# Rescheduling of the feed-forward weight preparation (ternarising, bias folding, value-buffer clears) and of early normalisation and rounding work across the first chunk

A Trainium2 kernel in raw Bass, reviewed for correctness before it was run.

## The reference

~~~python
import numpy as np
import jax
import jax.numpy as jnp
def _softmax(x, axis=-1):
    return jax.nn.softmax(x, axis=axis)
def _gelu(x):
    return jax.nn.gelu(x, approximate=True)
def _silu(x):
    return jax.nn.silu(x)
def _sigmoid(x):
    return jax.nn.sigmoid(x)
def _layernorm(x, axis=-1, eps=1e-05):
    m = jnp.mean(x, axis=axis, keepdims=True)
    v = jnp.var(x, axis=axis, keepdims=True)
    return (x - m) / jnp.sqrt(v + eps)
def _scatter_add(tgt, idx, src, axis=0):
    return tgt.at[idx].add(src)
def _segment_sum(src, seg, n):
    return jax.ops.segment_sum(src, seg, n)
kernel_name = 'mk_seq_preln_d1_jaxref_r4_fe9ed5'
def setup_inputs(seed: int=0):
    np.random.seed(seed)
    _w = jnp.asarray
    def _L0_attn_setup():
        import jax, jax.numpy as jnp
        import numpy as np
        MODEL_DIM = 256
        NUM_HEADS = 16
        HEAD_DIM = MODEL_DIM // NUM_HEADS
        WINDOW_SIZE = 64
        BATCH = 1
        SEQ_LEN = 1024
        def local_causal_bias(seq_len, window_size, dtype):
            i = jnp.arange(seq_len)[:, None]
            j = jnp.arange(seq_len)[None, :]
            allowed = (j <= i) & (j > i - window_size)
            neg_inf = jnp.array(-jnp.inf, dtype=dtype)
            return jnp.where(allowed, jnp.array(0.0, dtype=dtype), neg_inf)
        key = jax.random.key(seed)
        k_h, k_q, k_k, k_v, k_o = jax.random.split(key, 5)
        s = 1.0 / np.sqrt(MODEL_DIM)
        hidden = jax.random.normal(k_h, (BATCH, SEQ_LEN, MODEL_DIM), dtype=jnp.float32)
        Wq = jax.random.normal(k_q, (MODEL_DIM, MODEL_DIM), dtype=jnp.float32) * s
        Wk = jax.random.normal(k_k, (MODEL_DIM, MODEL_DIM), dtype=jnp.float32) * s
        Wv = jax.random.normal(k_v, (MODEL_DIM, MODEL_DIM), dtype=jnp.float32) * s
        Wo = jax.random.normal(k_o, (MODEL_DIM, MODEL_DIM), dtype=jnp.float32) * s
        return {'hidden': hidden, 'Wq': Wq, 'Wk': Wk, 'Wv': Wv, 'Wo': Wo}
    _L0_attn_in = _L0_attn_setup()
    def _L0_ffn_setup():
        import jax, jax.numpy as jnp
        import numpy as np
        EPS = 1e-05
        def _quantize(W):
            gamma = jnp.mean(jnp.abs(W))
            return jnp.clip(jnp.round(W / (gamma + EPS)), -1.0, 1.0)
        key = jax.random.key(seed)
        k_x, k_w1, k_b1, k_w2, k_b2 = jax.random.split(key, 5)
        n_embd = 256
        d_ff = 4 * n_embd
        B, S = (4, 1024)
        bound1 = 1.0 / np.sqrt(n_embd)
        bound2 = 1.0 / np.sqrt(d_ff)
        x = jax.random.normal(k_x, (B, S, n_embd), dtype=jnp.float32)
        W1 = jax.random.uniform(k_w1, (d_ff, n_embd), jnp.float32, -bound1, bound1)
        b1 = jax.random.uniform(k_b1, (d_ff,), jnp.float32, -bound1, bound1)
        W2 = jax.random.uniform(k_w2, (n_embd, d_ff), jnp.float32, -bound2, bound2)
        b2 = jax.random.uniform(k_b2, (n_embd,), jnp.float32, -bound2, bound2)
        return {'x': x, 'W1': W1, 'b1': b1, 'W2': W2, 'b2': b2}
    _L0_ffn_in = _L0_ffn_setup()
    _d = {'L0_attn_hidden': _L0_attn_in['hidden'], 'L0_attn_Wq': _L0_attn_in['Wq'], 'L0_attn_Wk': _L0_attn_in['Wk'], 'L0_attn_Wv': _L0_attn_in['Wv'], 'L0_attn_Wo': _L0_attn_in['Wo'], 'L0_ffn_W1': _L0_ffn_in['W1'], 'L0_ffn_b1': _L0_ffn_in['b1'], 'L0_ffn_W2': _L0_ffn_in['W2'], 'L0_ffn_b2': _L0_ffn_in['b2']}
    _x0 = _d['L0_attn_hidden']
    _d['L0_attn_hidden'] = jax.random.normal(jax.random.fold_in(jax.random.key(seed), 1), (4, 2048, 256), dtype=_x0.dtype)
    del _x0
    return _d
def reference(L0_attn_hidden, L0_attn_Wq, L0_attn_Wk, L0_attn_Wv, L0_attn_Wo, L0_ffn_W1, L0_ffn_b1, L0_ffn_W2, L0_ffn_b2):
    def _L0_attn_ref(hidden, Wq, Wk, Wv, Wo):
        import jax, jax.numpy as jnp
        import numpy as np
        MODEL_DIM = 256
        NUM_HEADS = 16
        HEAD_DIM = MODEL_DIM // NUM_HEADS
        WINDOW_SIZE = 64
        BATCH = 1
        SEQ_LEN = 1024
        def local_causal_bias(seq_len, window_size, dtype):
            i = jnp.arange(seq_len)[:, None]
            j = jnp.arange(seq_len)[None, :]
            allowed = (j <= i) & (j > i - window_size)
            neg_inf = jnp.array(-jnp.inf, dtype=dtype)
            return jnp.where(allowed, jnp.array(0.0, dtype=dtype), neg_inf)
        B, S, D = hidden.shape
        def proj(x, W):
            y = jnp.einsum('bsd,ed->bse', x, W)
            return y.reshape(B, S, NUM_HEADS, HEAD_DIM).transpose(0, 2, 1, 3)
        q = proj(hidden, Wq)
        k = proj(hidden, Wk)
        v = proj(hidden, Wv)
        scale = 1.0 / np.sqrt(HEAD_DIM)
        bias = local_causal_bias(S, WINDOW_SIZE, hidden.dtype)
        scores = jnp.einsum('bhqd,bhkd->bhqk', q, k) * scale + bias
        attn = jax.nn.softmax(scores, axis=-1)
        out = jnp.einsum('bhqk,bhkd->bhqd', attn, v)
        out = out.transpose(0, 2, 1, 3).reshape(B, S, D)
        return jnp.einsum('bsd,ed->bse', out, Wo)
    def _L0_ffn_ref(x, W1, b1, W2, b2):
        import jax, jax.numpy as jnp
        import numpy as np
        EPS = 1e-05
        def _quantize(W):
            gamma = jnp.mean(jnp.abs(W))
            return jnp.clip(jnp.round(W / (gamma + EPS)), -1.0, 1.0)
        Wq1 = _quantize(W1)
        Wq2 = _quantize(W2)
        h = jax.nn.relu(jnp.einsum('bsd,fd->bsf', x, Wq1) + b1)
        out = jnp.einsum('bsf,df->bsd', h, Wq2) + b2
        return out
    x = L0_attn_hidden
    x = x + _L0_attn_ref(_layernorm(x, axis=-1), L0_attn_Wq, L0_attn_Wk, L0_attn_Wv, L0_attn_Wo)
    x = x + _L0_ffn_ref(_layernorm(x, axis=-1), L0_ffn_W1, L0_ffn_b1, L0_ffn_W2, L0_ffn_b2)
    return x
_drawn_inputs = setup_inputs
def setup_inputs(seed=0):
    import zlib
    import numpy as np
    out = dict(_drawn_inputs(seed))
    spreads = {}
    factors = {'L0_ffn_b1': 22.137, 'L0_ffn_b2': 64.0}
    for name, (base, spread) in spreads.items():
        noise = np.random.default_rng([zlib.crc32(name.encode()), seed]).standard_normal(out[name].shape)
        drawn = base * np.exp(spread * noise) if base else spread * noise
        out[name] = jnp.asarray(drawn.astype(out[name].dtype))
    for name, factor in factors.items():
        out[name] = (out[name] * factor).astype(out[name].dtype)
    return out
~~~

## The kernel before

This version passed the check below.

Parts that the change does not touch are left out, as marked.

~~~python
import concourse.bass as bass
from concourse import mybir
from contextlib import ExitStack
TOK, D, F = 8192, 256, 1024
CH = 512
NCH = TOK // CH
PER_BATCH = 2048 // CH
NQ = NCH * 16
NEG = -1e30
NX = 6
PARTS = ((0, 0), (1, 0), (0, 1))
WS = 256.0
A_T, A_Q, A_K, A_V = (1, 2), (4, 14), (5, 15), (10, 11)
A_STATS, A_RSTD, A_NORM = (-23, -22), -18, (-14, -12)
Q_DMA, K_DMA, V_DMA, A_CARRY = (7, 17), (6, 16), 13, 1
C_WO, C_STATS, C_RSTD, C_NORM = (7, 12), (8, 14), (10, 16), (10, 16)
C_T, C_F, C_Y = (11, 17), (13, 19), (18, 25)
OUT_DMA, X_DMA = (21, 28), 31
PV_LAG, O_ADD, O_SPLIT0, O_SPLIT1 = 8, 9, 16, 9
ROUNDED = (0, 1, 3, 8, 9, 11, 12, 13, 15)
L_MAX, L_EXP, L_INV, L_NORM, L_TURN, L_PART = 0, 1, 2, 2, 3, 4
NP = 3
W_ABS, W_TERNARY = (-4, -3, 1, 3), 5
SLOTS = range(-44, NQ + 48)
def by_gpsimd(n):
    return n < 16 or n % 16 in ROUNDED
def rounded(n):
    return sum(not by_gpsimd(q) for q in range(n + 1))
def chunk_at(n, pos, first):
    c, r = divmod(n - pos, 16)
    c += first
    return c if r == 0 and 0 <= c < NCH else None
def stage_a(n, pos):
    return chunk_at(n, pos, 1)
def norm_at(n, pos):
    c = stage_a(n, pos)
    return 2 if stage_a(n - 7, pos) == 2 else None if c == 2 else c
def spread(n, pos, soonest):
    c = stage_a(n, pos)
    return 0 if n == soonest - 16 else c or None
def stage_c(n, pos):
    return chunk_at(n, pos, -1)
def group_at(n, lag):
    g, r = divmod(n - lag, 4)
    return g if r == 0 and 0 <= g < 4 * NCH else None
def values_at(n, lag):
    return 0 if n == lag + 2 else group_at(n, lag) or None
def _turns():
    pos = {("C", "wo0"): C_WO[0], ("C", "wo1"): C_WO[1]}
    for h in range(2):
        pos["C", f"t{h}"] = C_T[h]
        pos["C", f"y{h}"] = C_Y[h]
        for f in range(4):
            pos["C", f"f{h}{f}"] = C_F[h] + f
    for i, p in enumerate((A_T[0], A_T[1], A_Q[0], A_K[0], A_V[0], A_V[1], A_Q[1], A_K[1])):
        pos["A", i] = p
    order = [(16 * (c + (1 if stage == "C" else -1)) + p, stage == "A", i, stage, c, name)
             for c in range(NCH) for i, ((stage, name), p) in enumerate(pos.items())]
    turn, holder, nxt = {}, {}, 0
    for slot, _, _, stage, c, name in sorted(order):
        nxt = nxt + 1 if slot >= W_TERNARY + 16 else (nxt + 1) % 2
        bank = 4 + nxt % 4
        if stage == "A" and c == 0 and 2 <= name < 6:
            bank = name - 2
        turn[stage, c, name] = bank, holder.get(bank)
        holder[bank] = stage, c, name
    names = [key[1:] for key in turn if key[0] == "C"]
    split = [key for key in names if key[1][0] in "tf"]
    return turn, {key: i for i, key in enumerate(names)}, {key: i for i, key in enumerate(split)}
TURN, USE, SPLIT = _turns()
def build(nc, x_d, wq_d, wk_d, wv_d, wo_d, w1_d, b1_d, w2_d, b2_d, identf_d, mask_d, maskf_d, out_d):
    f32, f16, b16 = mybir.dt.float32, mybir.dt.float16, mybir.dt.bfloat16
    ALU, ACT, AX = mybir.AluOpType, mybir.ActivationFunctionType, mybir.AxisListType
    x_t = x_d.rearrange("b s d -> (b s) d").rearrange("(c t p) d -> c p t d", p=128, t=4)
    out_t = out_d.rearrange("b s d -> (b s) d").rearrange("(c t p) d -> c p t d", p=128, t=4)
    with ExitStack() as ctx:
        def sb(name, shape, dt):
            return ctx.enter_context(nc.sbuf_tensor(name, shape, dt))
        def sem(name):
            return ctx.enter_context(nc.semaphore(name))
# ... lines 81 to 132 left out
        banks = [ctx.enter_context(nc.psum_tensor(f"ps{i}", [128, 512], f32)) for i in range(8)]
        sbank, pvbank, cbank = banks[0:3], banks[3], banks[6:8]
        d_x = [sem(f"d_x{i}") for i in range(NX)]
        d_xb, d_id, d_m, d_b = sem("d_xb"), sem("d_id"), sem("d_m"), sem("d_b")
# ... lines 137 to 141 left out
        s_sc, s_pv, s_a, s_c = sem("s_sc"), sem("s_pv"), sem("s_a"), sem("s_c")
        s_wp, s_tp, s_gt, s_fp = sem("s_wp"), sem("s_tp"), sem("s_gt"), sem("s_fp")
        s_mx, s_rd, s_tr = sem("s_mx"), sem("s_rd"), sem("s_tr")
        s_alo, s_cdv, s_osum, s_olo1 = sem("s_alo"), sem("s_cdv"), sem("s_osum"), sem("s_olo1")
# ... lines 146 to 148 left out
        s_xn0 = sem("s_xn0")
        s_gs, s_thr, s_tb, s_td = sem("s_gs"), sem("s_thr"), sem("s_tb"), sem("s_td")
        s_fe = sem("s_fe")
        s_ex, s_hi, s_ahi, s_chi = sem("s_ex"), sem("s_hi"), sem("s_ahi"), sem("s_chi")
        s_oc, s_ohi, s_whi, s_abs, s_mask = sem("s_oc"), sem("s_ohi"), sem("s_whi"), sem("s_abs"), sem("s_mask")
        s_nm, s_lo, s_powA, s_rsA, s_powC, s_rsC = (
            sem("s_nm"), sem("s_lo"), sem("s_powA"), sem("s_rsA"), sem("s_powC"), sem("s_rsC"))
        s_car, s_oh0, s_olo0, s_hp = sem("s_car"), sem("s_oh0"), sem("s_olo0"), sem("s_hp")
        s_bz, s_bh, s_bias, s_zq, s_zv = sem("s_bz"), sem("s_bh"), sem("s_bias"), sem("s_zq"), sem("s_zv")
        nat = {n: xs[2 + i // 2][:, 2 * (i % 2):2 * (i % 2) + 2, :] for i, n in enumerate("qkvo")}
        n1, n2 = (vb[2][:, 2 * i:2 * i + 2].rearrange("p m a b c d e -> p (m a b c d e)").bitcast(f32) for i in range(2))
        junk = [hT[i // 2][:, 4 * (i % 2):4 * (i % 2) + 4, :].rearrange("p a b -> p (a b)") for i in range(4)]
        n1, n2 = n1.rearrange("p (a b) -> p a b", b=256), n2.rearrange("p (a b) -> p a b", b=1024)
        below = oT[1][:, :, :].rearrange("p a b -> p (a b)").bitcast(f32)
        def a_bank(c, w):
            return banks[TURN["A", c, w - 8 * c][0]]
        def c_bank(c, name):
            return banks[TURN["C", c, name][0]]
        def place_k(e, c, t):
            e.wait_ge(s_alo, 8 * c + 4 + 4 * t)
            if c >= 1:
                e.wait_ge(s_car, 2 * (c - 1) + t + 1)
            else:
                e.wait_ge(s_zq, 1)
            for g in (2 * t, 2 * t + 1):
                if c >= 1:
# ... lines 175 to 179 left out
        def place_q(e, c, t, heads):
            e.wait_ge(s_alo, 8 * c + 3 + 4 * t)
            if c >= 1:
                e.wait_ge(s_sc, 16 * (c - 1) + 8 * t + 8)
            else:
                e.wait_ge(s_zq, 1)
            for v in range(2):
# ... lines 187 to 192 left out
        def _(e):
            def place_v(c, m):
# ... lines 195 to 199 left out
                for h in range(4):
                    src = vd[32 * m:32 * m + 32, :, :, :, h, :].rearrange("p t g v d -> p (t g v) d")
                    dst = vb[b][32 * h:32 * h + 32, m, :, :, :, h, :].rearrange("p t g v d -> p (t g v) d")
                    e.dma_start(dst, src).then_inc(d_v[b], 16)
            def store(c, u):
                e.wait_ge(s_cdv, USE[c, f"y{u}"] + 1)
# ... lines 206 to 240 left out
        def _(e):
# ... lines 242 to 248 left out
            def carry(c):
                for t in range(2):
# ... lines 251 to 254 left out
                    e.tensor_copy(kst[c % 2][t][:, :, 0:64], kst[1 - c % 2][t][:, :, CH:]).then_inc(s_car, 1)
            def clear_values(b, m):
                ins = e.memset(vb[b][:, m].rearrange("p a b c d e -> p (a b c d e)").bitcast(f32), 0.0)
                if m == 3:
                    ins.then_inc(s_zv, 1)
            def biases():
                e.wait_ge(d_b, 64)
                e.tensor_copy(bp[:, :], bt[:, :]).then_inc(s_bh, 1)
# ... lines 263 to 281 left out
                e.tensor_tensor(p3, p3, rden[n % 4][:, :].unsqueeze(2).to_broadcast([128, 4, 96]),
                                ALU.mult).then_inc(s_nm, 1)
            def o_split(c):
                e.wait_ge(s_osum, 4 * c + 2)
                if c >= 1:
                    e.wait_ge(s_c, USE[c - 1, "wo1"] + 1)
                e.tensor_copy(oT[0][:, 0, :], osum[:, 0, :]).then_inc(s_oh0, 1)
                e.wait_ge(s_oh0, c + 1)
                e.tensor_tensor(oT[1][:, 0, :], osum[:, 0, :], oT[0][:, 0, :], ALU.subtract).then_inc(s_olo0, 1)
            def low(n):
                g = n // 4
                o = slice(384 * (n % 4), 384 * (n % 4) + 384)
                if by_gpsimd(n):
                    e.wait_ge(s_tr, n + 1)
                    if g >= 2:
                        e.wait_ge(s_pv, g - 1)
                    e.tensor_copy(th[g % 2][:, o], pt[n % 3][:, :]).then_inc(s_hp, 1)
                    e.wait_ge(s_hp, n + 1 - rounded(n))
                else:
                    e.wait_ge(s_hi, rounded(n))
                    if g >= 2:
                        e.wait_ge(s_pv, g - 1)
                e.tensor_tensor(tl[g % 2][:, o], pt[n % 3][:, :], th[g % 2][:, o], ALU.subtract).then_inc(s_lo, 1)
            for n in SLOTS:
                if n == SLOTS[0]:
                    clear_keys_and_queries()
                    e.wait_ge(s_const, 1)
                if n == -16:
                    e.wait_ge(s_xnA, 2)
                    for m in range(4):
                        clear_values(0, m)
                if n == -9:
                    biases()
                    for m in range(4):
                        clear_values(1, m)
                for h in range(2):
                    c = stage_c(n, C_RSTD[h])
                    if c is not None:
                        rstd_c(2 * c + h)
                c = norm_at(n, A_RSTD)
                if c is not None:
                    rstd_a(c)
                c = stage_a(n, A_CARRY)
                if c is not None and c >= 1:
                    carry(c)
                if n in (24, 25, 26, 27):
                    e.wait_ge(s_td, 8)
                    clear_values(2, n - 24)
                if 0 <= n - L_PART < NQ:
                    low(n - L_PART)
                if 0 <= n - L_NORM < NQ:
                    norm(n - L_NORM)
                gg = group_at(n, O_SPLIT0)
                if gg is not None and gg % 4 == 1:
                    o_split(gg // 4)
        @block.scalar
        def _(e):
            def load_x(c):
                e.dma_start(xs[c % NX][:, :, :], x_t[c]).then_inc(d_x[c % NX], 16)
            def masks():
                e.wait_ge(d_id, 16)
                e.activation(identb[:, :], identf[:, :], ACT.Copy)
                e.wait_ge(d_m, 32)
                e.activation(mask[:, :].rearrange("p (u j k) -> p u j k", j=2, k=32),
                             pr[0][:, :].rearrange("p (u j k) -> p u j k", j=3, k=32)[:, :, 0:3:2, :], ACT.Copy)
                e.activation(maskf[:, :], pr[1][:, :], ACT.Copy).then_inc(s_mask, 1)
            def weights(ws):
                for w in ws:
                    n, t = "qkvo"[w // 2], w % 2
                    e.wait_ge(s_wp, w + 1)
                    e.activation(wT[n][0][:, t, :], banks[4 + w % 4][:, 0:256], ACT.Copy,
                                 scale=WS * (0.25 if n == "q" else 1.0)).then_inc(s_whi, 1)
            def magnitudes(j):
                e.wait_ge(d_w["1" if j < 2 else "2"], 16)
                w = (n1 if j < 2 else n2).rearrange("p a b -> p (a b)")[:, 1024 * (j % 2):1024 * (j % 2) + 1024]
                e.activation(junk[j], w, ACT.Abs, accum_out=gpart[:, j // 2, j % 2:j % 2 + 1]).then_inc(s_abs, 1)
            def fold_w1(j):
                cols = slice(512 * (j % 2), 512 * (j % 2) + 512)
                dst = (w1T[:, 0, cols], w1L[:, cols], w1T[:, 1, cols])[j // 2]
                e.wait_ge(s_fp, (1, 2, 3, 4, 6, 6)[j])
                e.activation(dst, cbank[j % 2][:, :], ACT.Copy).then_inc(s_fe, 1)
            def exps(n):
                p, r, m, bank = pr[n % NP], rsum[n % 4], negm[n % 4], sbank[n % 3]
                e.wait_ge(s_mx, n + 1)
                if n >= NP:
                    e.wait_ge(s_tr, n - NP + 1)
                if n >= 4:
                    e.wait_ge(s_rd, n - 3)
                for u in range(4):
                    ins = e.activation(p[:, 96 * u:96 * u + 96], bank[:, 96 * u:96 * u + 96], ACT.Exp,
                                       bias=m[:, u:u + 1], accum_out=r[:, u:u + 1])
                ins.then_inc(s_ex, 1)
            def high(n):
# ... lines 375 to 378 left out
                e.activation(th[g % 2][:, 384 * (n % 4):384 * (n % 4) + 384], pt[n % 3][:, :],
                             ACT.Copy).then_inc(s_hi, 1)
            def a_norm(c, u):
                e.wait_ge(s_rsA, c + 1)
                if c >= 1:
                    e.wait_ge(s_a, 8 * (c - 1) + 2)
                for t in (2 * u, 2 * u + 1):
                    ins = e.activation(xnA[:, t, :], xs[c % NX][:, t, :], ACT.Identity,
                                       bias=shiftA[c % 2][:, t:t + 1], scale=rstdA[c % 2][:, t:t + 1])
                ins.then_inc(s_xnA, 1 if c else 2)
            def c_norm(c, u):
                h = 2 * c + u
# ... lines 391 to 397 left out
            def o_high(c):
                e.wait_ge(s_osum, 4 * c + 4)
                if c >= 1:
                    e.wait_ge(s_c, USE[c - 1, "wo1"] + 1)
                e.activation(oT[0][:, 1, :], osum[:, 1, :], ACT.Copy).then_inc(s_ohi, 1)
            def a_t(c, k):
                w = 8 * c + k
                e.wait_ge(s_a, w + 1)
                e.activation(xTA[0][:, k, :], a_bank(c, w)[:, :], ACT.Copy).then_inc(s_ahi, 1)
            def a_q(c, t):
                w = 8 * c + 2 + 4 * t
                e.wait_ge(s_a, w + 1)
                if c >= 1:
                    e.wait_ge(d_q[t], 128 * c)
                e.activation(qst[t][:, 0, :], a_bank(c, w)[:, :], ACT.Copy, scale=1 / WS).then_inc(s_ahi, 1)
            def a_k(c, t):
                w = 8 * c + 3 + 4 * t
                e.wait_ge(s_a, w + 1)
                if c >= 2:
                    e.wait_ge(s_car, 2 * (c - 2) + t + 1)
                    for g in (2 * t, 2 * t + 1):
                        e.wait_ge(d_k[g], 16 * (c - 1))
                e.activation(kst[c % 2][t][:, 0, 64:], a_bank(c, w)[:, :], ACT.Copy, scale=1 / WS).then_inc(s_ahi, 1)
            def a_v(c, u):
                w = 8 * c + 4 + u
# ... lines 423 to 425 left out
                e.activation(vd[:, 2 * u:2 * u + 2, :, 0].rearrange("p t g h d -> p (t g) (h d)"),
                             a_bank(c, w)[:, :].rearrange("p (a b) -> p a b", b=64), ACT.Copy, scale=1 / WS).then_inc(s_ahi, 1)
            def o_copy(gg):
                c, g = gg // 4, gg % 4
# ... lines 430 to 432 left out
                e.activation(osum[64 * (g % 2):64 * (g % 2) + 64, g // 2, :], pvbank[64:128, :],
                             ACT.Copy).then_inc(s_oc, 1)
            def c_t(c, h):
                e.wait_ge(s_c, USE[c, f"t{h}"] + 1)
                e.activation(xTC[0][:, :, :].rearrange("p a b -> p (a b)"), c_bank(c, f"t{h}")[:, :],
                             ACT.Copy).then_inc(s_chi, 1)
            def c_f(c, h, f):
                e.wait_ge(s_c, USE[c, f"f{h}{f}"] + 1)
                e.activation(hT[0][:, 2 * f:2 * f + 2, :].rearrange("p a b -> p (a b)"), c_bank(c, f"f{h}{f}")[:, :],
                             ACT.Relu).then_inc(s_chi, 1)
            for n in SLOTS:
# ... lines 444 to 450 left out
                    load_x(2)
                if n == -6:
                    weights(range(6, 8))
                    masks()
                if n == A_K[0] + 2 - 16:
                    place_q(e, 0, 0, range(2, 4))
                    place_k(e, 0, 0)
                if n in (3, 9, 15):
                    e.wait_ge(s_wlo, 8)
                    load_x((n + 15) // 6)
                if n in W_ABS:
                    magnitudes(W_ABS.index(n))
                if 0 <= n - W_TERNARY - 9 < 6:
                    fold_w1(n - W_TERNARY - 9)
                c = stage_c(n, X_DMA)
                if c is not None and c + NX < NCH:
                    e.wait_ge(d_out[c % 2], 32 * (c // 2 + 1))
                    load_x(c + NX)
                if 0 <= n - L_PART < NQ and not by_gpsimd(n - L_PART):
                    high(n - L_PART)
                gg = values_at(n, PV_LAG + 1)
                if gg is not None:
                    o_copy(gg)
                for h in range(2):
                    c = stage_c(n, C_T[h] + 1)
                    if c is not None:
                        c_t(c, h)
                    for f in range(4):
                        c = stage_c(n, C_F[h] + f + 1)
                        if c is not None:
                            c_f(c, h, f)
                for t in range(2):
                    c = stage_a(n, A_T[t] + 1)
                    if c is not None:
                        a_t(c, t)
                    c = stage_a(n, A_Q[t] + 1)
                    if c is not None:
                        a_q(c, t)
                    c = stage_a(n, A_K[t] + 1)
                    if c is not None:
                        a_k(c, t)
                    c = stage_a(n, A_V[t] + 1)
                    if c is not None:
                        a_v(c, t)
                if 0 <= n - L_EXP < NQ:
                    exps(n - L_EXP)
                for u in range(2):
# ... lines 498 to 500 left out
                    c = norm_at(n, A_NORM[u])
                    if c is not None and (c, u) != (0, 1):
                        a_norm(c, u)
                gg = group_at(n, O_SPLIT1)
# ... lines 505 to 507 left out
        def _(e):
# ... lines 509 to 524 left out
            def weights(ws):
                for w in ws:
                    n, t, bank = "qkvo"[w // 2], w % 2, banks[4 + w % 4]
                    hi, lo, src = wT[n][0][:, t, :], wT[n][1][:, t, :], bank[:, 0:256]
                    e.wait_ge(s_whi, w + 1)
                    e.scalar_tensor_tensor(out=lo, in0=src, scalar=WS * (0.25 if n == "q" else 1.0), in1=hi,
                                           op0=ALU.mult, op1=ALU.subtract).then_inc(s_wlo, 1)
            def bias_low():
                e.wait_ge(s_bh, 1)
                e.tensor_tensor(bp[32:64, :], bt[32:64, :], bp[32:64, :], ALU.subtract).then_inc(s_bias, 1)
            def sums():
                e.wait_ge(s_abs, 4)
                e.tensor_reduce(gsum[:, :], gpart[:, :, :], AX.X, ALU.add).then_inc(s_gs, 1)
            def thresholds():
                e.wait_ge(s_gt, 1)
                e.tensor_scalar(thr[:, :], cbank[0][:, 0:2], 1.0 / (D * F), 1e-5, ALU.mult, ALU.add).then_inc(s_thr, 1)
                e.wait_ge(s_thr, 1)
                e.tensor_scalar(nthr[:, :], thr[:, :], -0.5, None, ALU.mult).then_inc(s_thr, 1)
                e.wait_ge(s_thr, 2)
                e.tensor_scalar(thr[:, :], thr[:, :], 0.5, None, ALU.mult).then_inc(s_thr, 1)
                e.wait_ge(s_thr, 3)
            def ternary(j):
                bank, k = cbank[(j + 1) % 2], j // 4
                if j < 4:
                    dst = w1T[:, j // 2, (j % 2) * 512:(j % 2) * 512 + 512]
                else:
                    dst = w2T[:, 2 * (j - 4):2 * (j - 4) + 2, :].rearrange("p a b -> p (a b)")
                e.wait_ge(s_tp, j + 1)
                if j:
                    e.wait_ge(s_td, j)
                e.tensor_scalar(below[:, :], bank[:, :], nthr[:, k:k + 1], None, ALU.is_lt).then_inc(s_tb, 1)
                e.wait_ge(s_tb, j + 1)
                e.scalar_tensor_tensor(out=dst, in0=bank[:, :], scalar=thr[:, k:k + 1], in1=below[:, :],
                                       op0=ALU.is_gt, op1=ALU.subtract).then_inc(s_td, 1)
            def biggest(n):
                e.wait_ge(s_sc, n + 1)
# ... lines 561 to 618 left out
            def o_add(gg):
                g = gg % 4
                dst = osum[64 * (g % 2):64 * (g % 2) + 64, g // 2, :]
                e.wait_ge(s_oc, gg + 1)
                e.tensor_tensor(dst, pvbank[0:64, :], dst, ALU.add).then_inc(s_osum, 1)
            def o_low(c):
                e.wait_ge(s_ohi, c + 1)
                e.tensor_tensor(oT[1][:, 1, :], osum[:, 1, :], oT[0][:, 1, :], ALU.subtract).then_inc(s_olo1, 1)
            def residual(c, u, name):
                x2 = xs[c % NX][:, 2 * u:2 * u + 2, :].rearrange("p a b -> p (a b)")
                e.wait_ge(s_c, USE[c, name] + 1)
                e.scalar_tensor_tensor(out=x2, in0=c_bank(c, name)[:, :], scalar=1 / WS if name[0] == "w" else 1.0,
                                       in1=x2, op0=ALU.mult, op1=ALU.add).then_inc(s_cdv, 1)
            def c_stats(c, u):
# ... lines 633 to 650 left out
            def c_f(c, h, f):
                hi, lo = (hT[p][:, 2 * f:2 * f + 2, :].rearrange("p a b -> p (a b)") for p in range(2))
                e.wait_ge(s_chi, SPLIT[c, f"f{h}{f}"] + 1)
                e.scalar_tensor_tensor(out=lo, in0=c_bank(c, f"f{h}{f}")[:, :], scalar=0.0, in1=hi,
                                       op0=ALU.max, op1=ALU.subtract).then_inc(s_cdv, 1)
            for n in SLOTS:
                if n == SLOTS[0]:
                    consts()
                if n == -16:
                    weights(range(6))
                if n == -6:
                    weights(range(6, 8))
                if n == -1:
                    fold_consts()
                if n == 0:
                    bias_low()
                if n == W_TERNARY - 2:
                    sums()
                if n == W_TERNARY:
                    thresholds()
                if 0 <= n - 1 - W_TERNARY < 8:
                    ternary(n - 1 - W_TERNARY)
                if 0 <= n - L_INV < NQ:
                    inverse(n - L_INV)
                if 0 <= n - L_TURN < NQ:
                    turn(n - L_TURN)
                gg = values_at(n, O_ADD)
                if gg is not None:
                    o_add(gg)
                if 0 <= n - L_MAX < NQ:
                    biggest(n - L_MAX)
                for u in range(2):
                    c = stage_c(n, C_WO[u] + 1)
                    if c is not None:
# ... lines 685 to 695 left out
                for t in range(2):
                    c = stage_a(n, A_T[t] + 1)
                    if c is not None:
                        a_t(c, t)
                    c = stage_a(n, A_Q[t] + 1)
                    if c is not None:
                        a_q(c, t)
                    c = stage_a(n, A_K[t] + 1)
                    if c is not None:
                        a_k(c, t)
                    c = stage_a(n, A_V[t] + 1)
                    if c is not None:
                        a_v(c, t)
# ... lines 709 to 719 left out
                gg = group_at(n, O_SPLIT1)
                if gg is not None and gg % 4 == 3:
                    o_low(gg // 4)
        @block.tensor
        def _(e):
            def weights(ws):
                for w in ws:
                    n, t, bank = "qkvo"[w // 2], w % 2, banks[4 + w % 4]
                    e.wait_ge(d_w[n], 32 if n == "q" else 16)
                    if w >= 4:
                        e.wait_ge(s_wlo, w - 3)
                    for c in range(2):
                        ins = e.transpose(bank[:, c * 128:(c + 1) * 128], nat[n][:, c, t * 128:(t + 1) * 128],
                                          identf[:, :])
                    ins.then_inc(s_wp, 1)
            def mean():
                e.wait_ge(s_gs, 1)
                e.matmul(cbank[0][:, 0:2], onesf[:, 0:128], gsum[:, :], start=True, stop=True).then_inc(s_gt, 1)
            def ternary(j):
                bank = cbank[(j + 1) % 2]
                if j == 0:
                    e.wait_ge(d_w["1"], 16)
                    e.wait_ge(d_w["2"], 16)
                if j == 1:
                    e.wait_ge(s_thr, 1)
                if j >= 2:
                    e.wait_ge(s_td, j - 1)
                for k in range(4):
                    if j < 4:
                        src = n1[:, 4 * (j % 2) + k, (j // 2) * 128:(j // 2) * 128 + 128]
                    else:
                        f = 2 * (j - 4) + k // 2
                        src = n2[:, k % 2, f * 128:f * 128 + 128]
                    ins = e.transpose(bank[:, k * 128:(k + 1) * 128], src, identf[:, :])
                ins.then_inc(s_tp, 1)
            def fold_w1(j):
                bank, cols = cbank[j % 2], slice(512 * (j % 2), 512 * (j % 2) + 512)
                if j == 0:
                    e.wait_ge(s_fc, 2)
                    e.wait_ge(s_bias, 1)
                if j < 2:
                    e.wait_ge(s_td, 8)
                    e.matmul(bank[:, :], identh[:, :], w1T[:, 0, cols], start=True, stop=False)
                    ins = e.matmul(bank[:, :], fold[0][:, :], w1T[:, 1, cols], start=False, stop=True)
                else:
                    e.wait_ge(s_fe, j - 1)
                    e.matmul(bank[:, :], fold[1][:, :], w1T[:, 1, cols], start=True, stop=False)
                    ins = e.matmul(bank[:, :], fold[2 if j >= 4 else 3][:, :], bp[:, cols], start=False, stop=True)
                ins.then_inc(s_fp, 1)
            def scores(n):
                c, g, iq = n // 16, n // 4 % 4, n % 4
                bank = sbank[n % 3]
                first = c % PER_BATCH == 0 and iq == 0
                if n >= 3:
                    e.wait_ge(s_ex, n - 2)
                else:
                    e.wait_ge(s_mask, 1)
                    e.wait_ge(s_alo, n + 3)
                e.wait_ge(d_q[g // 2], 128 * (c + 1))
                e.wait_ge(d_k[g], 16 * (c + 1))
                if first:
                    e.matmul(bank[:, 0:384], identb[:, :], maskf[:, :], start=True, stop=False, skip_group_check=True)
                else:
                    ends = bank[:, 0:384].rearrange("p (u j k) -> p u j k", j=3, k=32)[:, :, 0:3:2, :]
                    e.matmul(ends, identb[:, :], mask[:, :].rearrange("p (u j k) -> p u j k", j=2, k=32),
                             start=True, stop=False, skip_group_check=True)
                for u in range(4):
                    blk = 4 * iq + u
                    for m in range(2):
                        ins = e.matmul(bank[:, 96 * u:96 * u + 96], qbd[g // 2][:, g % 2, 128 * blk:128 * blk + 128],
                                       ks[g][:, m, 32 * blk:32 * blk + 96], start=False,
                                       stop=(m == 1 and u == 3), skip_group_check=True)
                ins.then_inc(s_sc, 1)
            def values(gg):
# ... lines 794 to 796 left out
                if gg >= 1:
                    e.wait_ge(s_osum, gg)
                else:
                    e.wait_ge(s_alo, 6)
                k0 = 0 if c % PER_BATCH == 0 else -2
                for k in range(k0, 16):
                    i0, i1 = max(k, 0), min(k + 3, 16)
                    off, num = 64 * i0 + 32 * k + 64, i1 - i0
                    lhs = vb[(c if k >= 0 else c - 1) % 3][:, k % 4, k % 16 // 4, g].rearrange("p v h d -> p (v h d)")
                    for tt in (th, tl):
                        rhs = tt[gg % 2][:, off:off + 64 * num].rearrange("p (a b) -> p a b", b=64)[:, :, 0:32]
                        ins = e.matmul(pvbank[:, 32 * i0:32 * i1], lhs, rhs, start=(k == k0 and tt is th),
                                       stop=(k == 15), skip_group_check=True)
                ins.then_inc(s_pv, 1)
            def free(stage, c, name):
                bank, held = TURN[stage, c, name]
                if held is None and bank < 4:
                    return banks[bank]
                if held is None and bank < 6:
                    e.wait_ge(s_wlo, 6)
                elif held is None:
                    e.wait_ge(s_fe, 6)
                elif held[0] == "A":
                    e.wait_ge(s_alo, 8 * held[1] + held[2] + 1)
                else:
                    e.wait_ge(s_cdv, USE[held[1:]] + 1)
                return banks[bank]
            def a_t(c, k):
                bank = free("A", c, k)
                for t in range(4):
                    if t % 2 == 0:
                        e.wait_ge(s_xnA, 2 * c + 1 + t // 2)
                        if c == 0 and t == 2:
                            e.wait_ge(s_xn0, 1)
                    ins = e.transpose(bank[:, 128 * t:128 * t + 128], xnA[:, t, k * 128:(k + 1) * 128], identf[:, :])
                ins.then_inc(s_a, 1)
            def a_qk(c, t, n):
                bank = free("A", c, (2, 6)[t] + "qk".index(n))
                e.wait_ge(s_ahi, 8 * c + 2)
                m = 0
# ... lines 837 to 855 left out
            def wo(c, u):
                bank = free("C", c, f"wo{u}")
                e.wait_ge(s_td, 8)
                e.wait_ge(s_olo0, c + 1)
                e.wait_ge(s_olo1, c + 1)
# ... lines 861 to 877 left out
            def c_f(c, h, f):
                bank = free("C", c, f"f{h}{f}")
                if c == 0:
                    e.wait_ge(s_fe, 6)
                e.wait_ge(s_chi, SPLIT[c, f"t{h}"] + 1)
                for j in range(2):
                    ff, o = slice((2 * f + j) * 128, (2 * f + j + 1) * 128), slice(j * 256, j * 256 + 256)
                    for xp in range(2):
                        if xp:
                            e.wait_ge(s_cdv, USE[c, f"t{h}"] + 1)
                        for k in range(2):
                            w = w1L[:, ff] if xp and k else w1T[:, k, ff]
                            ins = e.matmul(bank[:, o], w, xTC[xp][:, k, :], start=(xp + k == 0),
                                           stop=(xp + k == 2))
                ins.then_inc(s_c, 1)
            def c_y(c, h, t):
                bank = free("C", c, f"y{h}")
                o = slice(t * 256, (t + 1) * 256)
                e.matmul(bank[:, o], ones[:, 0:128], bp[:, F:], start=True, stop=False)
                for hp, done, count in ((0, s_chi, SPLIT), (1, s_cdv, USE)):
                    for f in range(8):
                        if f % 2 == 0:
                            e.wait_ge(done, count[c, f"f{h}{f // 2}"] + 1)
                        ins = e.matmul(bank[:, o], hT[hp][:, f, t * 128:(t + 1) * 128], w2T[:, f, :],
                                       start=False, stop=(f == 7 and hp == 1))
                if t:
                    ins.then_inc(s_c, 1)
            def idle(count):
                for _ in range(count):
                    e.matmul(banks[3][:, 0:256], ones[:, 0:128], ones[:, :], start=True, stop=True)
            e.wait_ge(s_const, 2)
            idle(28)
            e.wait_ge(d_id, 16)
            for n in SLOTS:
                if n == -16:
                    weights(range(4))
                    idle(8)
                    weights(range(4, 6))
                    idle(6)
                if n == -6:
                    weights(range(6, 8))
                if n == W_TERNARY - 1:
                    mean()
                if W_TERNARY <= n < W_TERNARY + 8:
                    ternary(n - W_TERNARY)
                if W_TERNARY + 8 <= n < W_TERNARY + 14:
                    fold_w1(n - W_TERNARY - 8)
                if 0 <= n < NQ:
                    scores(n)
                gg = values_at(n, PV_LAG)
                if gg is not None:
                    values(gg)
                for h in range(2):
                    c = stage_c(n, C_WO[h])
                    if c is not None:
                        wo(c, h)
                    c = stage_c(n, C_T[h])
                    if c is not None:
                        c_t(c, h)
# ... lines 937 to 944 left out
                for t in range(2):
                    c = stage_a(n, A_T[t])
                    if c is not None:
                        a_t(c, t)
                    c = stage_a(n, A_Q[t])
                    if c is not None:
                        a_qk(c, t, "q")
                    c = stage_a(n, A_K[t])
                    if c is not None:
                        a_qk(c, t, "k")
                    c = stage_a(n, A_V[t])
                    if c is not None:
                        a_v(c, t)
_INS = ["L0_attn_hidden", "L0_attn_Wq", "L0_attn_Wk", "L0_attn_Wv", "L0_attn_Wo",
# ... lines 959 to 969 left out
def kernel(**inputs):
# ... lines 971 to 975 left out
    for name, a in [(n, inputs[n]) for n in _INS] + list(_constants().items()):
        a = np.ascontiguousarray(a)
        arrays[f"in_{name}"] = a
        args.append(nc.dram_tensor(f"in_{name}", a.shape, mybir.dt.from_np(a.dtype), kind="ExternalInput").ap())
    out = nc.dram_tensor("out", (4, 2048, 256), mybir.dt.float32, kind="ExternalOutput").ap()
# ... lines 981 to 984 left out
~~~

## The change

The change spreads the one-time preparation of W1, W2 and the biases more evenly over the first chunk. Ternary steps run every second slot, and the last four use one PSUM bank so that folding can proceed in the other bank at the same time. Chunk 1's normalisation is delayed by seven slots as chunk 2's already was. Bias preparation moves earlier, the comparison scratch moves out of `oT[1]`, and the first sixteen score tiles use the steady split of rounding between ScalarE and GpSimd.

~~~diff
--- before.py
+++ after.py
@@ -19,23 +19,22 @@
 PV_LAG, O_ADD, O_SPLIT0, O_SPLIT1 = 8, 9, 16, 9
 ROUNDED = (0, 1, 3, 8, 9, 11, 12, 13, 15)
 L_MAX, L_EXP, L_INV, L_NORM, L_TURN, L_PART = 0, 1, 2, 2, 3, 4
 NP = 3
-W_ABS, W_TERNARY = (-4, -3, 1, 3), 5
+V_CLEAR = (16, 18, 22, 26)
+W_ABS, W_TERNARY, W_FOLD = (1, 2, 3, 4), (6, 8, 10, 12, 14, 16, 18, 20), (15, 16, 17, 18, 19, 20)
 SLOTS = range(-44, NQ + 48)
-def by_gpsimd(n):
-    return n < 16 or n % 16 in ROUNDED
 def rounded(n):
-    return sum(not by_gpsimd(q) for q in range(n + 1))
+    return n // 16 * (16 - len(ROUNDED)) + sum(q not in ROUNDED for q in range(n % 16 + 1))
 def chunk_at(n, pos, first):
     c, r = divmod(n - pos, 16)
     c += first
     return c if r == 0 and 0 <= c < NCH else None
 def stage_a(n, pos):
     return chunk_at(n, pos, 1)
 def norm_at(n, pos):
-    c = stage_a(n, pos)
-    return 2 if stage_a(n - 7, pos) == 2 else None if c == 2 else c
+    c, late = stage_a(n, pos), stage_a(n - 7, pos)
+    return late if late in (1, 2) else None if c in (1, 2) else c
 def spread(n, pos, soonest):
     c = stage_a(n, pos)
     return 0 if n == soonest - 16 else c or None
 def stage_c(n, pos):
@@ -57,9 +56,9 @@
     order = [(16 * (c + (1 if stage == "C" else -1)) + p, stage == "A", i, stage, c, name)
              for c in range(NCH) for i, ((stage, name), p) in enumerate(pos.items())]
     turn, holder, nxt = {}, {}, 0
     for slot, _, _, stage, c, name in sorted(order):
-        nxt = nxt + 1 if slot >= W_TERNARY + 16 else (nxt + 1) % 2
+        nxt = nxt + 1 if slot >= W_FOLD[5] + 2 else (nxt + 1) % 2
         bank = 4 + nxt % 4
         if stage == "A" and c == 0 and 2 <= name < 6:
             bank = name - 2
         turn[stage, c, name] = bank, holder.get(bank)
@@ -158,9 +157,9 @@
         nat = {n: xs[2 + i // 2][:, 2 * (i % 2):2 * (i % 2) + 2, :] for i, n in enumerate("qkvo")}
         n1, n2 = (vb[2][:, 2 * i:2 * i + 2].rearrange("p m a b c d e -> p (m a b c d e)").bitcast(f32) for i in range(2))
         junk = [hT[i // 2][:, 4 * (i % 2):4 * (i % 2) + 4, :].rearrange("p a b -> p (a b)") for i in range(4)]
         n1, n2 = n1.rearrange("p (a b) -> p a b", b=256), n2.rearrange("p (a b) -> p a b", b=1024)
-        below = oT[1][:, :, :].rearrange("p a b -> p (a b)").bitcast(f32)
+        below = hT[1][:, 4:8, :].rearrange("p a b -> p (a b)").bitcast(f32)
         def a_bank(c, w):
             return banks[TURN["A", c, w - 8 * c][0]]
         def c_bank(c, name):
             return banks[TURN["C", c, name][0]]
@@ -290,9 +289,9 @@
                 e.tensor_tensor(oT[1][:, 0, :], osum[:, 0, :], oT[0][:, 0, :], ALU.subtract).then_inc(s_olo0, 1)
             def low(n):
                 g = n // 4
                 o = slice(384 * (n % 4), 384 * (n % 4) + 384)
-                if by_gpsimd(n):
+                if n % 16 in ROUNDED:
                     e.wait_ge(s_tr, n + 1)
                     if g >= 2:
                         e.wait_ge(s_pv, g - 1)
                     e.tensor_copy(th[g % 2][:, o], pt[n % 3][:, :]).then_inc(s_hp, 1)
@@ -309,10 +308,10 @@
                 if n == -16:
                     e.wait_ge(s_xnA, 2)
                     for m in range(4):
                         clear_values(0, m)
+                    biases()
                 if n == -9:
-                    biases()
                     for m in range(4):
                         clear_values(1, m)
                 for h in range(2):
                     c = stage_c(n, C_RSTD[h])
@@ -323,11 +322,12 @@
                     rstd_a(c)
                 c = stage_a(n, A_CARRY)
                 if c is not None and c >= 1:
                     carry(c)
-                if n in (24, 25, 26, 27):
-                    e.wait_ge(s_td, 8)
-                    clear_values(2, n - 24)
+                if n in V_CLEAR:
+                    m = V_CLEAR.index(n)
+                    e.wait_ge(s_td, 4 if m < 2 else 8)
+                    clear_values(2, m)
                 if 0 <= n - L_PART < NQ:
                     low(n - L_PART)
                 if 0 <= n - L_NORM < NQ:
                     norm(n - L_NORM)
@@ -357,10 +357,10 @@
                 e.activation(junk[j], w, ACT.Abs, accum_out=gpart[:, j // 2, j % 2:j % 2 + 1]).then_inc(s_abs, 1)
             def fold_w1(j):
                 cols = slice(512 * (j % 2), 512 * (j % 2) + 512)
                 dst = (w1T[:, 0, cols], w1L[:, cols], w1T[:, 1, cols])[j // 2]
-                e.wait_ge(s_fp, (1, 2, 3, 4, 6, 6)[j])
-                e.activation(dst, cbank[j % 2][:, :], ACT.Copy).then_inc(s_fe, 1)
+                e.wait_ge(s_fp, j + 1)
+                e.activation(dst, cbank[0][:, :], ACT.Copy).then_inc(s_fe, 1)
             def exps(n):
                 p, r, m, bank = pr[n % NP], rsum[n % 4], negm[n % 4], sbank[n % 3]
                 e.wait_ge(s_mx, n + 1)
                 if n >= NP:
@@ -459,15 +459,16 @@
                     e.wait_ge(s_wlo, 8)
                     load_x((n + 15) // 6)
                 if n in W_ABS:
                     magnitudes(W_ABS.index(n))
-                if 0 <= n - W_TERNARY - 9 < 6:
-                    fold_w1(n - W_TERNARY - 9)
+                for j in range(6):
+                    if n - 1 == W_FOLD[j]:
+                        fold_w1(j)
                 c = stage_c(n, X_DMA)
                 if c is not None and c + NX < NCH:
                     e.wait_ge(d_out[c % 2], 32 * (c // 2 + 1))
                     load_x(c + NX)
-                if 0 <= n - L_PART < NQ and not by_gpsimd(n - L_PART):
+                if 0 <= n - L_PART < NQ and (n - L_PART) % 16 not in ROUNDED:
                     high(n - L_PART)
                 gg = values_at(n, PV_LAG + 1)
                 if gg is not None:
                     o_copy(gg)
@@ -543,9 +544,9 @@
                 e.wait_ge(s_thr, 2)
                 e.tensor_scalar(thr[:, :], thr[:, :], 0.5, None, ALU.mult).then_inc(s_thr, 1)
                 e.wait_ge(s_thr, 3)
             def ternary(j):
-                bank, k = cbank[(j + 1) % 2], j // 4
+                bank, k = cbank[(j + 1) % 2 if j < 4 else 1], j // 4
                 if j < 4:
                     dst = w1T[:, j // 2, (j % 2) * 512:(j % 2) * 512 + 512]
                 else:
                     dst = w2T[:, 2 * (j - 4):2 * (j - 4) + 2, :].rearrange("p a b -> p (a b)")
@@ -659,18 +660,17 @@
                 if n == -16:
                     weights(range(6))
                 if n == -6:
                     weights(range(6, 8))
-                if n == -1:
+                if n == -8:
                     fold_consts()
-                if n == 0:
                     bias_low()
-                if n == W_TERNARY - 2:
+                if n == W_TERNARY[0] - 2:
                     sums()
-                if n == W_TERNARY:
+                if n == W_TERNARY[0]:
                     thresholds()
-                if 0 <= n - 1 - W_TERNARY < 8:
-                    ternary(n - 1 - W_TERNARY)
+                if n - 1 in W_TERNARY:
+                    ternary(W_TERNARY.index(n - 1))
                 if 0 <= n - L_INV < NQ:
                     inverse(n - L_INV)
                 if 0 <= n - L_TURN < NQ:
                     turn(n - L_TURN)
@@ -735,16 +735,16 @@
             def mean():
                 e.wait_ge(s_gs, 1)
                 e.matmul(cbank[0][:, 0:2], onesf[:, 0:128], gsum[:, :], start=True, stop=True).then_inc(s_gt, 1)
             def ternary(j):
-                bank = cbank[(j + 1) % 2]
+                bank = cbank[(j + 1) % 2 if j < 4 else 1]
                 if j == 0:
                     e.wait_ge(d_w["1"], 16)
                     e.wait_ge(d_w["2"], 16)
                 if j == 1:
                     e.wait_ge(s_thr, 1)
                 if j >= 2:
-                    e.wait_ge(s_td, j - 1)
+                    e.wait_ge(s_td, j - 1 if j < 4 else j)
                 for k in range(4):
                     if j < 4:
                         src = n1[:, 4 * (j % 2) + k, (j // 2) * 128:(j // 2) * 128 + 128]
                     else:
@@ -752,18 +752,20 @@
                         src = n2[:, k % 2, f * 128:f * 128 + 128]
                     ins = e.transpose(bank[:, k * 128:(k + 1) * 128], src, identf[:, :])
                 ins.then_inc(s_tp, 1)
             def fold_w1(j):
-                bank, cols = cbank[j % 2], slice(512 * (j % 2), 512 * (j % 2) + 512)
+                bank, cols = cbank[0], slice(512 * (j % 2), 512 * (j % 2) + 512)
                 if j == 0:
                     e.wait_ge(s_fc, 2)
                     e.wait_ge(s_bias, 1)
+                if j == 0:
+                    e.wait_ge(s_td, 4)
+                else:
+                    e.wait_ge(s_fe, j)
                 if j < 2:
-                    e.wait_ge(s_td, 8)
                     e.matmul(bank[:, :], identh[:, :], w1T[:, 0, cols], start=True, stop=False)
                     ins = e.matmul(bank[:, :], fold[0][:, :], w1T[:, 1, cols], start=False, stop=True)
                 else:
-                    e.wait_ge(s_fe, j - 1)
                     e.matmul(bank[:, :], fold[1][:, :], w1T[:, 1, cols], start=True, stop=False)
                     ins = e.matmul(bank[:, :], fold[2 if j >= 4 else 3][:, :], bp[:, cols], start=False, stop=True)
                 ins.then_inc(s_fp, 1)
             def scores(n):
@@ -815,8 +817,9 @@
                 if held is None and bank < 6:
                     e.wait_ge(s_wlo, 6)
                 elif held is None:
                     e.wait_ge(s_fe, 6)
+                    e.wait_ge(s_td, 8)
                 elif held[0] == "A":
                     e.wait_ge(s_alo, 8 * held[1] + held[2] + 1)
                 else:
                     e.wait_ge(s_cdv, USE[held[1:]] + 1)
@@ -915,14 +918,15 @@
                     weights(range(4, 6))
                     idle(6)
                 if n == -6:
                     weights(range(6, 8))
-                if n == W_TERNARY - 1:
+                if n == W_TERNARY[0] - 1:
                     mean()
-                if W_TERNARY <= n < W_TERNARY + 8:
-                    ternary(n - W_TERNARY)
-                if W_TERNARY + 8 <= n < W_TERNARY + 14:
-                    fold_w1(n - W_TERNARY - 8)
+                if n in W_TERNARY:
+                    ternary(W_TERNARY.index(n))
+                for j in range(6):
+                    if n == W_FOLD[j]:
+                        fold_w1(j)
                 if 0 <= n < NQ:
                     scores(n)
                 gg = values_at(n, PV_LAG)
                 if gg is not None:
~~~

## The check

The check is the build for the chip, then a run in the instruction-level simulator with its race detector on. The run must end, and the outputs must be finite and agree with the reference within bounds. The ways it can end:

A. it passes
B. a data race: two accesses to the same memory (SBUF, PSUM or DRAM) that nothing orders, a PSUM bank conflict among them
C. a semaphore race: a wait that different increments can meet, or an increment or clear that is not ordered with a wait and can change what the wait sees
D. deadlock or hang: instructions wait on each other for ever, whether the build finds the cycle, the simulator stops, or the run times out
E. NaN or inf turns up in an output or on the way
F. wrong values: finite, but they differ from the reference by more than the check allows
G. a read of memory that was never written or still holds another tile's data, or an access out of bounds
H. the build refuses the kernel: no space, an operand or instruction that the hardware rules do not allow, or a check of the builder such as low-precision accumulation
I. the chip stops the program with an error

## The review, before the run

**PSUM banks 6 and 7 (`cbank`) carry the most risk.**
- The mean uses bank 6. `ternary(1)` reuses it after `s_thr` 1, which the tensor_scalar reading the mean raises.
- `ternary(2)` and `ternary(3)` wait for `s_td` 1 and 2, the readers of the same bank two steps earlier.
- From j=4 both engines pick `cbank[1]`, and the wait becomes `s_td` j. So j=4 waits for 4 and j=7 for 7, and the previous reader of bank 7 has always finished.
- `fold_w1` stays in bank 6. Step 0 waits for `s_td` 4, which covers bank 6's last reader, `ternary(3)`, and all four writes of `w1T`. Step j waits for `s_fe` j, so ScalarE has emptied the bank.

**Handing banks 6 and 7 to the rotation.**
- With the threshold `W_FOLD[5] + 2` = 22, every A use through slot 21 stays out of banks 6 and 7.
- `wo0` at 23 takes bank 5. Bank 6 is first taken at slot 26 and bank 7 at 27.
- Both have no holder, so `free` waits for `s_fe` 6 and the new `s_td` 8. This covers the fold bank and the ternary bank.

**In-place fold.**
- ScalarE now waits for `s_fp` j+1 instead of 6 at j=4.
- Step 4 overwrites `w1T[:, 1, 0:512]`. Its readers are folds 0, 2 and 4, all done at `s_fp` 5. Fold 5 reads the other 512 columns.

**`below` in `hT[1][:, 4:8]`.**
- It is 1024 fp16, or 512 fp32, the same size as before.
- It overlaps `junk[3]`, which ScalarE wrote before `s_abs` 4; `sums` waits for that.
- The first real write to this half of `hT[1]` is VectorE's `c_f` for chunk 0 after slot 30. It waits on `s_chi`, behind a TensorE that has passed `wo`'s `s_td` 8.
- The move is needed: `o_split(0)` writes `oT[1]` at slot 20, and ternary work now runs to slot 21.

**Clears of `vb[2]`.**
- m=0,1 cover W1 (`n1`) and wait for `s_td` 4. m=2,3 cover W2 (`n2`) and wait for 8.
- The abs reads precede the thresholds, so they are ordered too.
- `s_zv` still rises at m=3, now at slot 26; chunk 2's value placement is nominally at slot 29.

**Deadlock.**
- TensorE slot 16 waits for `s_fe` 1 from ScalarE slot 16. ScalarE's slot 15 needs scores only through 15, and its fold in slot 16 comes before `exps(16)`.
- TensorE slot 19 needs ScalarE slot 19, behind `a_norm(3, 0)` at 18, which waits for `s_a` 18. That is `a_t(2, 1)` in TensorE slot 18, already issued, and ScalarE's fold in slot 18 precedes that norm.
- GpSimd slot 22 waits for `ternary(7)` at VectorE slot 21, fed by TensorE slot 20.
- VectorE slot 4 waits for `magnitudes(3)` at the head of ScalarE slot 4. TensorE's mean follows at 5 and the thresholds at 6.

**Rounding counts.**
- `rounded` gives 7 per 16 plus the remainder, equal to the number of `high` calls.
- `n + 1 - rounded(n)` equals the GpSimd copies through n. For n=2 these are 1 and 2.
- `low(n)` waits for `high(n)` of the same slot, as in the later steady state.

**Chunk 1 delay.**
- `rstd_a(1)` is at -11 and the norms at -7 and -5. TensorE reads `xnA` for chunk 1 at slots 1 and 2 behind `s_xnA` 3 and 4.
- The order over chunks stays monotonic: norms at -7, 9 and 18 for chunks 1, 2 and 3.

**Least trusted place.** This is the earlier bias chain. GpSimd now waits for `d_b` 64 at slot -16, before `rstd_a(1)`, and VectorE waits for `s_bh` at -8. If the bias loads were queued behind a wait on later chunk-0 work, such as value placement needing `a_v` at -4, this would be a cycle. The issuing lines and `fold_consts` are not shown; loads issued at start-up close the concern. Hidden uses of `by_gpsimd`, or of `W_TERNARY` as an integer, would break the build.

**Numerics.** The arithmetic is unchanged; only engines, banks and times move. Every new buffer use writes before it reads.

Chances: A 87%, B 4%, C 1%, D 4%, E 0.5%, F 1.5%, G 0.5%, H 1%, I 0.5%.

Forecast: A.

## The result

The version passed the check. It also gave the right result on a Trainium2 chip.

## An earlier try

An earlier version of this change failed with a data race:

~~~text
RaceCondition: Single-core race (core 0)
WRITE(oTl) without proper synchronization with prior op WRITE(oTl) which is DVE instruction #160, but this WRITE is only synchronized with DVE instructions through #157.
Prior Instruction I-6838 : DVE TensorScalarPtr wait:S[s_td]>=7 out=[dt.float32@oTl_set:[[512, 128], [1, 512]]] in=[dt.float32@ps7_set:[[512, 128], [1, 512]], dt.float32@nthr_set+1:[[2, 128], [1, 1]]] op0=AluOpType.is_lt reverse0=False op1=AluOpType.bypass reverse1=False apply_transpose=False is_tensor_scalar_addr=False is_scalar_tensor_tensor=False is_tensor_tensor_scan=False negate_second_output=False  update:S[s_tb]++1
Current Instruction I-1226 :  PL TensorTensor wait:S[s_oh0]>=1 out=[dt.float16@oTl_set:[[1024, 128], [1, 512]]] in=[dt.float32@osum_set:[[1024, 128], [1, 512]], dt.float16@oTh_set:[[1024, 128], [1, 512]]] op=AluOpType.subtract  update:S[s_olo0]++1
~~~

From that version to this one:

~~~diff
--- before.py
+++ after.py
@@ -152,19 +152,19 @@
         s_oc, s_ohi, s_whi, s_abs, s_mask = sem("s_oc"), sem("s_ohi"), sem("s_whi"), sem("s_abs"), sem("s_mask")
         s_nm, s_lo, s_powA, s_rsA, s_powC, s_rsC = (
             sem("s_nm"), sem("s_lo"), sem("s_powA"), sem("s_rsA"), sem("s_powC"), sem("s_rsC"))
         s_car, s_oh0, s_olo0, s_hp = sem("s_car"), sem("s_oh0"), sem("s_olo0"), sem("s_hp")
         s_bz, s_bh, s_bias, s_zq, s_zv = sem("s_bz"), sem("s_bh"), sem("s_bias"), sem("s_zq"), sem("s_zv")
         nat = {n: xs[2 + i // 2][:, 2 * (i % 2):2 * (i % 2) + 2, :] for i, n in enumerate("qkvo")}
         n1, n2 = (vb[2][:, 2 * i:2 * i + 2].rearrange("p m a b c d e -> p (m a b c d e)").bitcast(f32) for i in range(2))
         junk = [hT[i // 2][:, 4 * (i % 2):4 * (i % 2) + 4, :].rearrange("p a b -> p (a b)") for i in range(4)]
         n1, n2 = n1.rearrange("p (a b) -> p a b", b=256), n2.rearrange("p (a b) -> p a b", b=1024)
-        below = oT[1][:, :, :].rearrange("p a b -> p (a b)").bitcast(f32)
+        below = hT[1][:, 4:8, :].rearrange("p a b -> p (a b)").bitcast(f32)
         def a_bank(c, w):
             return banks[TURN["A", c, w - 8 * c][0]]
         def c_bank(c, name):
             return banks[TURN["C", c, name][0]]
         def place_k(e, c, t):
             e.wait_ge(s_alo, 8 * c + 4 + 4 * t)
             if c >= 1:
                 e.wait_ge(s_car, 2 * (c - 1) + t + 1)
             else:
~~~

## Which parts matter

Each of these was run through the same check:

- the change without its part at lines 739 to 756 (from `bank = cbank[(j + 1) % 2]`) of the kernel before: failed with a data race ("PsumBankConflict: PSUM bank conflict (core 0): Activation READ(ps6) and the earlier PE WRITE(ps6) both use PSUM bank 6, partitions 0-31, and nothing orders them: the earlier instruction is PE instruction #405 and engine Activation is only synchronized with PE instructions through #386. Two engines may not access one 2048-byte PSUM bank within the same 32-partition quadrant at the same time, reads included and whether or not their bytes overlap (here partitions 0-127 on PE and 0-127 on Activation): the bank is one single-ported RAM per partition and the h")

## Why

**Scratch `below`.** An earlier try left it in `oT[1]`, and that run decides this place.
- The prior write waits on `S[s_td]>=7`. In VectorE's `ternary`, only j=7 gives that value (`e.wait_ge(s_td, j)`).
- The later write waits on `S[s_oh0]>=1`. That is `o_split(0)` on GpSimd, which writes `oT[1][:, 0, :]`.
- `o_split(0)` runs in GpSimd's slot 20 behind `e.wait_ge(s_osum, 4 * c + 2)`. The second `o_add` raises that count in VectorE's slot 13.
- In the old schedule `ternary(7)` also ran in slot 13, ahead of `o_add` in the loop body. The wait for `osum` therefore covered the scratch as well, although nothing named it. GpSimd's `norm` calls up to slot 20, which use the `rden` that VectorE's `inverse` appears to write, would have covered it too (their waits are left out).
- With `W_TERNARY[7]` at 20, VectorE runs `ternary(7)` in slot 21, after all of these, and the cover is gone.

In `hT[1][:, 4:8, :]` the scratch overlaps `junk[3]`. `sums` waits for `s_abs` 4 before any ternary step. The next writer is VectorE's own `c_f` for chunk 0. It waits on `s_chi`, and behind that stands a TensorE that has passed `wo`'s `e.wait_ge(s_td, 8)`.

**Banks 6 and 7.** Ternary steps 4 to 7 now keep to bank 7, and all folds to bank 6.
- TensorE and VectorE both use `cbank[(j + 1) % 2 if j < 4 else 1]`. TensorE's fold uses `cbank[0]`, and so does ScalarE's read.
- One run left out the part at lines 739 to 756. By its line range this takes in TensorE's ternary bank, its `s_td` wait and its fold bank.
- It failed with a conflict on bank 6: ScalarE reads it while a TensorE write there is unordered. With TensorE alternating again, odd ternary steps return to bank 6 among the folds.
- The run does not split the three lines. By the code, keeping `j - 1` for j≥4 would let TensorE from j=5 write bank 7 while VectorE still reads the previous step (not run).

**Fold handshake.** From j=1 TensorE waits for `s_fe` j before fold j, so bank 6 has been emptied. ScalarE waits for `s_fp` j+1.
- These two waits had to change together. Under the old tuple, ScalarE's `fold_w1(4)` in slot 20 would wait for `s_fp` 6.
- TensorE's `fold_w1(5)`, also in slot 20, raises that count. It would stand at `s_fe` 5, which only ScalarE's `fold_w1(4)` raises. That is a deadlock (not run).
- At `s_fp` 5 the overwrite of `w1T[:, 1, 0:512]` is safe, because folds 0, 2 and 4 were its only readers here.

**Handing over the banks.** With the threshold at 22, the rotation first takes bank 6 in slot 26 and bank 7 in slot 27. `free` waits for `s_fe` 6 and `s_td` 8. The second wait looks redundant, because TensorE already meets `s_td` 8 in `wo(0, 0)` in slot 23. No run tested the change without it.

**Clears of `vb[2]`.** m=0,1 overwrite `n1`, whose last transposes are behind `s_td` 4. m=2,3 overwrite `n2` and wait for 8. A wait of 4 for all four would not itself cover W2's transposes. Any cover would then have to come from other waits, such as one for `rden` in GpSimd's `norm(19)` in slot 21, since VectorE runs `inverse(19)` after `ternary(7)` in its slot 21 (not run).

**Counts and early work.** `rounded` adds 7 per 16 tiles, matching the `high` calls. Chunk 1's norms in slots -7 and -5 stay ahead of its transposes in slots 1 and 2. The bias copy in slot -16 depends on loads whose issuing lines are left out; the pass shows that no cycle forms there, but not why.

## On a chip

On the PSUM page of the Trainium skill, hardware neither arbitrates nor stalls two engines on one bank and quadrant, and readers near the edge of an overlap can get wrong data with no error raised. A simulator pass therefore leaves real timing open wherever an ordering was not modelled. Here the version also gave the right result on a Trainium2 chip, which shows that result and not every timing.

## The review in hindsight

The forecast was right. The runs bear out two of its steps. One was "The move is needed: `o_split(0)` writes `oT[1]` at slot 20, and ternary work now runs to slot 21", which is the race of the earlier try. The other was "From j=4 both engines pick `cbank[1]`" together with the fold in bank 6, which is the agreement that the run with a part left out destroyed.

Two points could be tighter. For ScalarE's changed `s_fp` wait the review argued only that the overwrite is safe. It did not note that the old value 6 would form a cycle with the new `s_fe` j wait, so the looser wait is required as well as allowed. It also credited `free`'s new `s_td` 8 with covering the handover, although `wo(0, 0)` in slot 23 already makes TensorE wait for that count before slots 26 and 27.

The place it trusted least, the earlier bias chain, held.

## What to carry to other kernels

When one-time work is moved later in a hand-synchronised schedule, list every scratch area that it borrows and find which wait kept the next owner away. That wait may belong to another buffer and cover the scratch only by program order, as `s_osum`, and probably the waits of `norm`, did in the old schedule here. When work is regrouped over PSUM banks, change the bank choice on the writing and reading engines together, because a mismatch can leave accesses to one bank that no wait orders, which the run here reported as a bank conflict.
